# A change to a kernel

A Trainium2 kernel in raw Bass. Each change is traced through the code before it is run; then its result is given, and at the end why.

## The inputs

From the reference program:

~~~python
kernel_name = 'mk_vit_tower_postln_d1_tok_img768_r4_ba472e'
~~~

The reference program's inputs, by name, type and shape:

~~~text
x: float32 [16, 3, 112, 112]
L0_tok_W: float32 [192, 768]
L0_tok_b: float32 [192]
L0_attn_Wq: float32 [192, 192]
L0_attn_Wk: float32 [192, 192]
L0_attn_Wv: float32 [192, 192]
L0_attn_Wu: float32 [192, 192]
L0_attn_Wg: float32 [36, 192]
L0_attn_Wo: float32 [192, 192]
L0_attn_prior_mu: float32 [1, 1, 12, 16]
L0_attn_prior_log_tau: float32 [1, 1, 12, 1]
L0_ffn_gate_weight: float32 [16, 192]
L0_ffn_Wg: float32 [16, 768, 192]
L0_ffn_Wu: float32 [16, 768, 192]
L0_ffn_Wd: float32 [16, 192, 768]
L0_ffn_Ws_g: float32 [384, 192]
L0_ffn_Ws_u: float32 [384, 192]
L0_ffn_Ws_d: float32 [192, 384]
~~~

## The kernel

This version passes the check below. Parts that the changes do not touch are left out, as marked.

~~~python
from contextlib import ExitStack
import concourse.bass as bass
from concourse import mybir
ALU = mybir.AluOpType
ACT = mybir.ActivationFunctionType
AX_X = mybir.AxisListType.X
F32 = mybir.dt.float32
I32 = mybir.dt.int32
U32 = mybir.dt.uint32
F32R = mybir.dt.float32r
IMAGES, PATCH, SIDE = 16, 16, 7
L = SIDE * SIDE
TOKENS = IMAGES * L
PIX = 3 * PATCH * PATCH
D = 192
H, DH = 12, 16
TT = 2 * L
NT = TOKENS // TT
KX = PIX // 128
KP = KX // 2
DK = D // 2
KA, KB = 128, D - 128
E = 16
CAP = -(-TOKENS * 2 // E)
F = 4 * D
FK = F // 128
FS = F // 2
FSK = FS // 128
HALF = TOKENS // 2
QUART = HALF // 2
ROUNDS = -(-CAP // 8)
YT = 112
NY = TOKENS // YT
NY_DVE = 4
FH = FK // 2
WG, WB, WD, WE = 0, 2 * F, 3 * F, 3 * F + FK * D
EPS = 1e-5
Y_BANKS = (0, 1, 2, 5, 7, 3, 4)
RING = 4
WRING = 5
SBUFS = 3
SMALL = 4
HP = 32
HG, HR = 3, 4
NH = NT // 2
SEQ = (0, 2, 1, 3, 4, 6, 5, 7)
WARM = 4
C_ID, C_TRI, C_REV = 0, 128, 128 + TT
C_SLO = C_REV + CAP
C_SHI = C_SLO + 128
C_COS = C_SHI + 128
C_SIN = C_COS + DH
C_T = C_SIN + DH
C_RT = C_T + 1
C_NRT = C_RT + 1
C_EPS = C_NRT + 1
C_RTB = C_EPS + 1
C_N = C_RTB + NH * H
P_BA, P_BB, P_TAU, P_N = 0, 1, 2, 2 + H
QK, VU = 2 * D, 2 * D + 2 * H
def build(nc, x, w_patch, w_proj, w_o, params, mu, consts, token_no, w_gate, w_exp, ws_gu, ws_d, out):
    h1_dram = nc.dram_tensor("h1_rows", (TOKENS, D + KB), F32, kind="Internal").ap()
    y_dram = nc.dram_tensor("y_rows", (TOKENS, D), F32, kind="Internal").ap()
    with ExitStack() as ctx:
        def sb(name, shape, dt=F32):
            return ctx.enter_context(nc.sbuf_tensor(name, shape, dt))
        def sem(name):
            return ctx.enter_context(nc.semaphore(name))
        banks = [ctx.enter_context(nc.psum_tensor(f"banks{2 * i}{2 * i + 1}", [128, 2, 512], F32)) for i in range(4)]
        bank = [banks[i // 2][:, i % 2, :] for i in range(8)]
        cst = sb("cst", [128, C_N])
        wgate_sb = sb("wgate_sb", [DK, 2, 128])
        h1 = sb("h1", [TT, NT, D])
        h1T = sb("h1T", [DK, 2, TOKENS])
        w_sb = sb("w_sb", [128, WRING, WE])
        wsgu_sb = sb("wsgu_sb", [DK, 2, 2 * FS])
        wsd_sb = sb("wsd_sb", [128, FSK, D])
        rank_in = sb("rank_in", [64, 3, HALF])
        attention = ctx.enter_context(ExitStack())
        def sa(name, shape, dt=F32):
            return attention.enter_context(nc.sbuf_tensor(name, shape, dt))
# ... lines 82 to 85 left out
        qk = sa("qk", [TT, NT, 2 * H * HP])
        qkT = sa("qkT", [128, 2, 2, HG * TT])
# ... lines 88 to 108 left out
        def sproj(name, shape, dt=F32):
            return projections.enter_context(nc.sbuf_tensor(name, shape, dt))
        x_sb = sproj("x_sb", [128, 2, KX, HALF])
        warm = sproj("warm", [128, HALF])
        wp_sb = sproj("wp_sb", [128, KX, D])
# ... lines 114 to 121 left out
        o_var = sa("o_var", [TT, SMALL, 3 * H])
        o_n = sa("o_n", [TT, SMALL, D])
        oT = sa("oT", [DK, 2, 2 * TT])
# ... lines 125 to 153 left out
        consts_in, par_in, rest_in, wo_in, ws_in, mu_in_row = (sem(n) for n in (
            "consts_in", "par_in", "rest_in", "wo_in", "ws_in", "mu_in_row"))
        proj_in = [sem(f"proj_in{c}") for c in range(2)]
        wp_in = [sem(f"wp_in{c}") for c in range(KP)]
        x_in = [[sem(f"x_in{h}{c}") for c in range(KP)] for h in range(2)]
# ... lines 159 to 163 left out
        qk_psum, vug_psum, qk_read, qk_ready, vug_ready, sq_ready, n2_ready, usum_done, u_read, s_ready, s_all = (
            sem(n) for n in ("qk_psum", "vug_psum", "qk_read", "qk_ready", "vug_ready", "sq_ready", "n2_ready",
                             "usum_done", "u_read", "s_ready", "s_all"))
# ... lines 167 to 170 left out
        qkT_psum, qkT_ready, score_done, p_ready, v3_zero, v3_ready, att_psum, mix_ready = (sem(n) for n in (
            "qkT_psum", "qkT_ready", "score_done", "p_ready", "v3_zero", "v3_ready", "att_psum", "mix_ready"))
        att_ready, osq_ready, ovar_ready, ostd_ready, on_ready, oT_psum, oT_ready, wo_done = (sem(n) for n in (
            "att_ready", "osq_ready", "ovar_ready", "ostd_ready", "on_ready", "oT_psum", "oT_ready", "wo_done"))
# ... lines 175 to 182 left out
        pick_ready, row_ready, score_ready, shared_y, base_ready, base_added, base_out, y_add, y_in = (
            sem(n) for n in ("pick_ready", "row_ready", "score_ready", "shared_y", "base_ready", "base_added",
                             "base_out", "y_add", "y_in"))
# ... lines 186 to 193 left out
        ident = cst[:, C_ID:C_ID + 128]
# ... lines 195 to 197 left out
        eps = cst[0:TT, C_EPS:C_EPS + 1]
# ... lines 199 to 207 left out
        def pair_tiles(p):
            return slice(SEQ[2 * p], SEQ[2 * p + 1] + 1, 2)
        def of_tile(j):
            return slice(j * TT, (j + 1) * TT)
        def r_bank(j):
            return bank[6 + j % 2]
        def m_bank(g):
            return bank[(2, 7)[g]]
        block = ctx.enter_context(nc.Block())
        @block.sync
        def _(sp):
            for c in range(KP):
                sp.dma_start(wp_sb[:, 2 * c:2 * c + 2, :], w_patch[:, 2 * c:2 * c + 2, :]).then_inc(wp_in[c], 16)
                sp.dma_start(x_sb[:, 0, 2 * c:2 * c + 2, :], x[0, c]).then_inc(x_in[0][c], 16)
            for part in (1, 0):
                sp.dma_start(wproj_sb[:, part, :], w_proj[part]).then_inc(proj_in[part], 16)
            for c in range(KP):
                sp.dma_start(x_sb[:, 1, 2 * c:2 * c + 2, :], x[1, c]).then_inc(x_in[1][c], 16)
            sp.wait_ge(tau_ready, 1)
            sp.dma_start(vug[TT:TT + 1, :, D:2 * D], mu_row[:, :].rearrange("p (o d) -> p o d", o=1)
                         .broadcast_to([1, NT, D])).then_inc(mu_in_row, 16)
            sp.dma_start(wo_sb[:, :, :], w_o).then_inc(wo_in, 16)
            sp.dma_start(wgate_sb[:, :, :], w_gate).then_inc(rest_in, 16)
            sp.dma_start(wsgu_sb[:, :, :], ws_gu).then_inc(ws_in, 16)
            sp.dma_start(wsd_sb[:, :, :], ws_d).then_inc(ws_in, 16)
            for e in range(WRING):
                sp.dma_start(w_sb[:, e, :], w_exp[e]).then_inc(w_in[e], 16)
            for j in range(NT):
                sp.wait_ge(h1_ready, j + 1)
                sp.dma_start(h1_dram[j * TT:(j + 1) * TT, 0:D], h1[:, j, :]).then_inc(h1_out, 16)
                sp.dma_start(h1_dram[j * TT:(j + 1) * TT, D:D + KB], h1[:, j, KA:D]).then_inc(h1_out, 16)
            sp.dma_start(token_sb[:, :], token_no).then_inc(tokens_in, 16)
            sp.wait_ge(base_added, 1)
            sp.dma_start(y_dram.rearrange("(j p) d -> p j d", j=NT), y_base[:, 1, :, :]).then_inc(base_out, 16)
            for e in range(WRING, E):
                sp.wait_ge(down_done, e - WRING + 1)
                sp.dma_start(w_sb[:, e % WRING, :], w_exp[e]).then_inc(w_in[e % WRING], 16)
            sp.wait_ge(y_add, 16 * (E - 2))
            sp.dma_start(y[:, :, :], y_dram.rearrange("(p t) d -> p t d", t=NY)).then_inc(y_in, 16)
            out_rows = out.rearrange("(p t) d -> p t d", t=NY)
            for part, done in ((slice(0, NY_DVE), y_norm), (slice(NY_DVE, NY), y_norm_act)):
                sp.wait_ge(done, part.stop - part.start)
                sp.dma_start(out_rows[:, part, :], y_n[:, part, :]).then_inc(y_out, 16)
            sp.wait_ge(y_out, 32)
        @block.tensor
        def _(pe):
            pe.wait_ge(warm_ready, 1)
            for n in range(WARM):
                pe.matmul(bank[2][0:TT, 0:HALF], warm[:, 0:TT], warm[:, :], start=True, stop=True)
            def keep_busy(n):
                for _ in range(n):
                    pe.matmul(bank[2][0:TT, 0:HALF], cst[:, 0:TT], cst[:, 0:HALF], start=True, stop=True)
            def embed_a(h, c):
                if h and c == 0:
                    pe.wait_ge(h0A_ready, h)
                pe.wait_ge(x_in[h][c], 16)
                if h == 0:
                    pe.wait_ge(wp_in[c], 16)
                for k in (2 * c, 2 * c + 1):
                    last = pe.matmul(bank[0][:, 0:HALF], wp_sb[:, k, 0:KA], x_sb[:, h, k, :],
                                     start=(k == 0), stop=(k == KX - 1))
                if c == KP - 1:
                    last.then_inc(emb_a_done, 1)
            def embed_b(h):
                if h:
                    pe.wait_ge(h0B_ready, h)
                for c in range(KX):
                    if c % 2 == 0:
                        pe.wait_ge(x_in[h][c // 2], 16)
                        if h == 0:
                            pe.wait_ge(wp_in[c // 2], 16)
                    for q in range(2):
                        last = pe.matmul(bank[1][q * KB:(q + 1) * KB, 0:QUART], wp_sb[:, c, KA:D],
                                         x_sb[:, h, c, q * QUART:(q + 1) * QUART], start=(c == 0), stop=(c == KX - 1))
                        if c == KX - 1:
                            last.then_inc(emb_b_done, 1)
            parts = ((0, 0, QK), (1, QK, VU))
            def project_low(p):
                g, c0 = p // 2, p % 2 * TT
                pe.wait_ge(h0B_ready, g + 1)
                if p:
                    pe.wait_ge(qk_read, 2 * p)
                    pe.wait_ge(vug_ready, 2 * p)
                for b, w0, n in parts:
                    if p == 0 and b == 0:
                        pe.wait_ge(proj_in[1], 16)
                    if p == 0 and b == 1:
                        pe.wait_ge(wv_ready, 1)
                    for q in range(2):
                        rows = slice(q * KB, (q + 1) * KB)
                        pe.matmul(bank[4 + 2 * q + b][0:TT, 0:n], h0TB[rows, g, c0:c0 + TT],
                                  wproj_sb[rows, 1, w0:w0 + n], start=True, stop=False)
            def project(n):
                j, q = SEQ[n], n % 2
                if q == 0:
                    pe.wait_ge(h0A_ready, n // 4 + 1)
                for b, w0, cs in parts:
                    if n == 0 and b == 0:
                        pe.wait_ge(proj_in[0], 16)
                    if n == 0 and b == 1:
                        pe.wait_ge(wv_ready, 2)
                    pe.matmul(bank[4 + 2 * q + b][0:TT, 0:cs], h0TA[:, of_tile(j)], wproj_sb[:, 0, w0:w0 + cs],
                              start=False, stop=True).then_inc((qk_psum, vug_psum)[b], 1)
            def sum_u(p):
                pe.wait_ge(vug_ready, 2 * p + 2)
                if p == 0:
                    pe.wait_ge(mu_in_row, 16)
                else:
                    pe.wait_ge(u_read, p)
                for q in range(2):
                    last = pe.matmul(bank[3 if p < 3 else 7][0:TT, q * D:(q + 1) * D], tri_mu,
                                     vug[:, SEQ[2 * p + q], D:2 * D], start=True, stop=True)
                last.then_inc(usum_done, 1)
            def turn_s(g):
                pe.wait_ge(s_all, g + 1)
                pe.transpose(m_bank(g)[0:NT * H, 0:TT], es_s[:, 1, :], ident[0:TT, 0:TT]).then_inc(sT_psum, 1)
            def turn_es(g):
                pe.wait_ge(sT_exp, g + 1)
                pe.transpose(m_bank(g)[0:TT, 128:128 + NT * H], sT[:, 2, :], ident[0:NT * H, 0:NT * H])\
                    .then_inc(es_psum, 1)
            def sum_es(g):
                pe.wait_ge(es_ready, g + 1)
                pe.matmul(m_bank(g)[0:TT, 256:256 + 2 * NH * H].rearrange("p (a b) -> p a b", a=2), tri,
                          es_s[:, :, cols(g)], start=True, stop=True).then_inc(cum_done, 1)
            def turn_qk(i):
                if i == 0:
                    pe.wait_ge(h0A_ready, 2)
                    pe.wait_ge(h0B_ready, 2)
                elif i == 1:
                    pe.wait_ge(qk_read, NT - 1)
                    pe.wait_ge(vug_ready, NT - 1)
                else:
                    pe.wait_ge(p_ready, 2 * i)
                pe.wait_ge(qk_ready, SEQ.index(i) + 1)
                for c in range(2 * HG):
                    last = pe.transpose(bank[4 * (i == 1) + c // HG][:, c % HG * TT:(c % HG + 1) * TT], qk[:, i, c * 128:(c + 1) * 128],
                                        ident[0:TT, 0:TT])
                last.then_inc(qkT_psum, 1)
            def scores(i):
                pe.wait_ge(qkT_ready, i + 1)
                if i == 0:
                    pe.wait_ge(cum_read, 1)
                    pe.wait_ge(u_read, 3)
                if i == 1:
                    pe.wait_ge(p_ready, 2)
                if i >= 3:
                    pe.wait_ge(oT_ready, i - 2)
                if i >= 5:
                    pe.wait_ge(h1T_ready, i - 4)
                for g in range(HG):
                    for r in range(HR):
                        rows = slice(r * HP, (r + 1) * HP)
                        last = pe.matmul(bank[r][0:TT, g * TT:(g + 1) * TT], qkT[rows, i % 2, 1, g * TT:(g + 1) * TT],
                                         qkT[rows, i % 2, 0, g * TT:(g + 1) * TT], start=True, stop=True)
                        if g == HG - 1:
                            last.then_inc(score_done, 1)
            def attend(j):
                pe.wait_ge(p_ready, 2 * (j + 1))
                pe.wait_ge(v3_ready, j + 1)
                if j == 0:
                    pe.wait_ge(qk_read, NT)
                    pe.wait_ge(vug_ready, NT)
                    pe.wait_ge(v3_zero, 1)
                else:
# ... lines 372 to 374 left out
                    last = pe.matmul(bank[4 + g][0:TT, at:at + 6 * DH],
                                     pT[:, j % 2, h % HR, h // HR * TT:(h // HR + 1) * TT],
                                     v3[:, j % 2, h * 3 * DH:(h + 2) * 3 * DH], start=True, stop=True)
                last.then_inc(att_psum, 1)
            def turn_o(j):
                pe.wait_ge(on_ready, j + 1)
                pe.wait_ge(p_ready, 2 * min(j + 3, NT))
                if j >= 1:
                    pe.wait_ge(oT_ready, j)
                for c in range(2):
                    last = pe.transpose(bank[2][0:DK, c * TT:(c + 1) * TT], o_n[:, j % SMALL, c * DK:(c + 1) * DK],
                                        ident[0:TT, 0:TT])
                last.then_inc(oT_psum, 1)
            def project_o(j):
                pe.wait_ge(oT_ready, j + 1)
                if j == 0:
                    pe.wait_ge(qk_read, NT)
                if j == 1:
                    pe.wait_ge(cum_read, 2)
# ... lines 394 to 402 left out
                pe.matmul(r_bank(j)[0:TT, D - 128:D], h0TB[:, j // NH, c0:c0 + TT],
                          cst[:, (C_SLO, C_SHI)[q]:(C_SLO, C_SHI)[q] + 128], start=False, stop=True).then_inc(wo_done, 1)
            def turn_h1(j):
                pe.wait_ge(h1_ready, j + 1)
                pe.wait_ge(p_ready, 2 * min(j + 5, NT))
                if j >= 1:
                    pe.wait_ge(h1T_ready, j)
                for c in range(2):
                    last = pe.transpose(bank[3][0:DK, c * TT:(c + 1) * TT], h1[:, j, c * DK:(c + 1) * DK],
                                        ident[0:TT, 0:TT])
                last.then_inc(h1T_psum, 1)
            def logits(j):
                pe.wait_ge(h1T_ready, j + 1)
                pe.wait_ge(h1_ready, min(j + 2, NT))
                for c in range(2):
                    last = pe.matmul(r_bank(j + 1)[:, D:D + TT], wgate_sb[:, c, :], h1T[:, c, of_tile(j)],
                                     start=(c == 0), stop=(c == 1))
                last.then_inc(logit_psum, 1)
            def shared_part(m, part):
                n, f = divmod(m, FSK)
                f0 = part * FS + f * 128
                for c in range(2):
                    last = pe.matmul(bank[4 * part + m % 2][:, 0:HALF], wsgu_sb[:, c, f0:f0 + 128],
                                     h1T[:, c, n * HALF:(n + 1) * HALF], start=(c == 0), stop=(c == 1))
                if part:
                    last.then_inc(shared_gu, 1)
            def shared(m):
# ... lines 430 to 432 left out
                shared_part(m, 1)
            def shared_down(j):
                pe.wait_ge(hs_ready, FSK if j < NT // 2 else 2 * FSK - 1)
                if j >= NT // 2:
                    pe.wait_ge(hs_last, 1)
                if j >= 2:
                    pe.wait_ge(base_ready, j - 1)
                else:
                    pe.wait_ge(logit_ready, NT)
                for f in range(FSK):
                    last = pe.matmul(bank[6 + j % 2][0:TT, 0:D], hsT[:, f, j * TT:(j + 1) * TT], wsd_sb[:, f, :],
                                     start=(f == 0), stop=(f == FSK - 1))
                last.then_inc(shared_y, 1)
            embed_a(0, 0)
            embed_a(0, 1)
            embed_b(0)
            embed_a(0, 2)
            project_low(0)
            project(0)
            project(1)
            for c in range(KP):
                embed_a(1, c)
            pe.wait_ge(consts_in, 16)
            sum_u(0)
            project_low(1)
            project(2)
            project(3)
            embed_b(1)
            sum_u(1)
            project_low(2)
            project(4)
            project(5)
            turn_s(0)
            turn_qk(0)
# ... lines 467 to 471 left out
            sum_es(0)
            scores(0)
            turn_qk(1)
            sum_u(3)
            pe.wait_ge(wo_in, 16)
            pe.wait_ge(rest_in, 16)
            for i in range(1, NT):
                scores(i)
                attend(i - 1)
                if i == 1:
                    turn_s(1)
                if i == 2:
                    turn_es(1)
                if i == 3:
                    sum_es(1)
                if i + 1 < NT:
                    turn_qk(i + 1)
                if i >= 2:
                    turn_o(i - 2)
                if i >= 3:
                    project_o(i - 3)
                if i >= 4:
                    turn_h1(i - 4)
                if i >= 5:
                    logits(i - 5)
            attend(NT - 1)
            turn_o(NT - 2)
            project_o(NT - 3)
            turn_h1(NT - 4)
# ... lines 501 to 507 left out
            logits(NT - 4)
            project_o(NT - 1)
            pe.wait_ge(mix_ready, NT)
            shared_part(0, 1)
            turn_h1(NT - 2)
            logits(NT - 3)
            turn_h1(NT - 1)
            logits(NT - 2)
            logits(NT - 1)
            pe.wait_ge(h1T_ready, NT)
            shared_part(1, 0)
            shared_part(1, 1)
            keep_busy(2)
            for m in range(2, 2 * FSK - 2):
                shared(m)
            shared_down(0)
            shared_down(1)
# ... lines 525 to 528 left out
            keep_busy(3)
            pe.wait_ge(top_ready, 1)
            pe.transpose(bank[3][0:CAP, 0:48], top_val[:, 0:CAP], ident[0:48, 0:48])
            pe.transpose(bank[3][0:CAP, 48:96], top_row[:, :], ident[0:48, 0:48]).then_inc(top_psum, 1)
            pe.wait_ge(topT_ready, 1)
            pe.matmul(bank[2][0:CAP, 0:2 * E], rev, top_T[:, :, 32:48], start=True, stop=True).then_inc(rev_psum, 1)
            for j in range(NT // 2, NT - 1):
                shared_down(j)
            def turn_x(e):
                pe.wait_ge(xg_in[e % RING], 16 * (e // RING + 1))
                if e >= 1:
                    pe.wait_ge(xT_ready, e)
                for c in range(2):
                    last = pe.transpose(bank[4][0:KA, c * CAP:(c + 1) * CAP], xg[:, e % RING, c * KA:(c + 1) * KA],
                                        ident[0:CAP, 0:CAP])
                last.then_inc(x_psum, 1)
# ... lines 545 to 566 left out
                for f in range(FK):
                    last = pe.matmul(bank[5 + e % 2][0:CAP, 0:D],
                                     hidT[:, e % 2, f // FH, f % FH * CAP:(f % FH + 1) * CAP],
                                     w_sb[:, e % WRING, WD + f * D:WD + (f + 1) * D],
                                     start=(f == 0), stop=(f == FK - 1))
                last.then_inc(down_done, 1)
            pe.wait_ge(base_ready, NT - 1)
            turn_x(0)
            shared_down(NT - 1)
            pe.wait_ge(row_ready, 1)
            for e in range(E):
                pe.wait_ge(w_in[e % WRING], 16 * (e // WRING + 1))
                pe.wait_ge(xT_ready, e + 1)
                gate_up_low(e)
                gate_up(e, 0)
# ... lines 582 to 587 left out
            pe.wait_ge(place_ready, 2)
            pe.wait_ge(base_ready, NT)
            pe.wait_ge(o_hi_ready, 1)
            for t in range(NY):
# ... lines 592 to 598 left out
            for t in range(NY):
                pe.matmul(bank[Y_BANKS[t]][0:YT, 0:D], place[:, t * YT:(t + 1) * YT], o_exp[:, (E - 1) % 2, :],
                          start=False, stop=True).then_inc(last_psum, 1)
        @block.scalar
        def _(act):
            act.dma_start(par[:, :], params).then_inc(par_in, 16)
            act.dma_start(mu_in[:, :], mu).then_inc(par_in, 16)
            act.dma_start(cst[:, :], consts).then_inc(consts_in, 16)
            def embedded_a(h):
                act.wait_ge(emb_a_done, h + 1)
                if h == 0:
                    act.wait_ge(par_in, 32)
                act.activation(h0TA[:, h * HALF:(h + 1) * HALF], bank[0][:, 0:HALF], ACT.Identity,
                               bias=par[:, P_BA:P_BA + 1]).then_inc(h0A_ready, 1)
            def copy_vug(n):
                act.wait_ge(vug_psum, n + 1)
                act.copy(vug[0:TT, SEQ[n], :], bank[5 + 2 * (n % 2)][0:TT, 0:VU]).then_inc(vug_ready, 1)
            def square(n):
                act.wait_ge(qk_ready, n + 1)
                if n >= 4:
                    act.wait_ge(n2_ready, n // 2 - 1)
                act.activation(heads(squares[:, n // 2 % 2, n % 2, :], 2 * H),
                               heads(qk[:, SEQ[n], :], 2 * H)[:, :, 0:DH], ACT.Square).then_inc(sq_ready, 1)
            def root_norm(g):
                act.wait_ge(n2_clip, g + 1)
                act.activation(rnorm[:, tiles(g), :], norm2[:, tiles(g), :], ACT.Sqrt).then_inc(norm_sqrt, 1)
            def tanh_gates(g):
                act.wait_ge(vug_ready, NH * (g + 1))
                act.activation(gates[:, tiles(g), :], vug[0:TT, tiles(g), 2 * D:VU], ACT.Tanh, scale=0.5)\
                    .then_inc(gate_ready, 1)
            def exp_s(g):
                act.wait_ge(sT_sub, g + 1)
                act.activation(sT[:, 2, :], sT[:, 1, :], ACT.Exp).then_inc(sT_exp, 1)
            def copy_qkT(i):
                act.wait_ge(qkT_psum, i + 1)
                if i >= 2:
                    act.wait_ge(score_done, HR * (i - 1))
                act.copy(qkT[:, i % 2, :, :], banks[2 * (i == 1)][:, :, 0:HG * TT]).then_inc(qkT_ready, 1)
            def square_o(j):
                act.wait_ge(att_ready, j + 1)
                if j >= 2:
                    act.wait_ge(ovar_ready, j - 1)
                act.activation(o_sq[:, j % 2, :], o_att[:, j % SMALL, :], ACT.Square).then_inc(osq_ready, 1)
            def root_o(j):
                act.wait_ge(ovar_ready, j + 1)
                act.activation(o_var[:, j % SMALL, H:2 * H], o_var[:, j % SMALL, 0:H], ACT.Sqrt, bias=eps,
                               scale=1.0 / DH).then_inc(ostd_ready, 1)
            def copy_oT(j):
                act.wait_ge(oT_psum, j + 1)
                if j >= 2:
                    act.wait_ge(wo_done, j - 1)
                act.copy(oT[:, j % 2, :], bank[2][0:DK, 0:2 * TT]).then_inc(oT_ready, 1)
            def root_r(j):
                act.wait_ge(r1_var, j + 1)
                act.activation(mv1[:, j % SMALL, 2:3], mv1[:, j % SMALL, 1:2], ACT.Sqrt, bias=eps).then_inc(r1_std, 1)
            def normalise_r(j):
                act.wait_ge(r1_ready, j + 1)
                act.activation(h1[:, j, :], r_bank(j)[0:TT, 0:D], ACT.Identity, bias=mv1[:, j % SMALL, 4:5],
                               scale=mv1[:, j % SMALL, 3:4]).then_inc(h1_ready, 1)
            def copy_h1T(j):
                act.wait_ge(h1T_psum, j + 1)
                act.copy(h1T[:, :, of_tile(j)], bank[3][0:DK, 0:2 * TT].rearrange("p (c t) -> p c t", c=2))\
                    .then_inc(h1T_ready, 1)
            def copy_logits(j):
                act.wait_ge(logit_psum, j + 1)
                rows = slice(j // NH * 32, j // NH * 32 + 32)
                act.copy(rank_in[rows, 0, of_tile(j % NH)], r_bank(j + 1)[rows, D:D + TT]).then_inc(logit_ready, 1)
            def silu_shared(m):
                act.wait_ge(shared_gu, m + 1)
# ... lines 668 to 689 left out
            square(4)
            square(5)
            copy_vug(6)
            copy_vug(7)
            square(6)
            copy_qkT(1)
            square(7)
            tanh_gates(1)
            for i in range(1, NT + 4):
                if i >= 4:
                    root_r(i - 4)
                if i == 2:
                    root_norm(1)
                if 2 <= i < NT + 2:
                    root_o(i - 2)
                if i >= 4:
                    normalise_r(i - 4)
                if i + 1 < NT:
                    copy_qkT(i + 1)
                if i == 1:
                    exp_s(1)
                if 2 <= i < NT + 2:
                    copy_oT(i - 2)
                if i >= 4:
                    copy_h1T(i - 4)
                if i >= 5:
                    copy_logits(i - 5)
                if i <= NT:
                    square_o(i - 1)
            copy_logits(NT - 1)
            def copy_base(j):
                act.wait_ge(shared_y, j + 1)
                act.copy(y_base[:, 0, j, :], bank[6 + j % 2][0:TT, 0:D]).then_inc(base_ready, 1)
            for m in range(2 * FSK):
                silu_shared(m)
# ... lines 725 to 727 left out
            act.wait_ge(top_psum, 1)
            act.copy(top_T[:, :, :].rearrange("p a b -> p (a b)"), bank[3][0:CAP, 0:96]).then_inc(topT_ready, 1)
            act.wait_ge(pick_ready, 1)
            act.activation(score[:, :], pick[:, 0, :], ACT.Sigmoid).then_inc(score_ready, 1)
            for j in range(NT // 2, NT - 1):
                copy_base(j)
            def copy_xT(e):
                act.wait_ge(x_psum, e + 1)
                if e >= 2:
                    act.wait_ge(gu_done, 2 * (e - 1))
                act.copy(xT[:, e % 2, :], bank[4][0:KA, 0:2 * CAP]).then_inc(xT_ready, 1)
            def silu_gate(e, h):
                act.wait_ge(gu_done, 2 * e + h + 1)
                if e >= 1:
                    act.wait_ge(h_ready, 2 * (e - 1) + h + 1)
                act.activation(silu_g[:, h, :], bank[2 * h][:, 0:FH * CAP], ACT.Silu).then_inc(silu_ready, 1)
            copy_xT(0)
            copy_base(NT - 1)
            for e in range(E):
                silu_gate(e, 0)
                silu_gate(e, 1)
                if e + 1 < E:
                    copy_xT(e + 1)
            act.wait_ge(out_ready, E - 1)
            act.copy(o_hi[:, :], o_exp[:, (E - 2) % 2, :]).then_inc(o_hi_ready, 1)
            act.wait_ge(y_var, 1)
            act.activation(std2[:, 1, :], std2[:, 0, :], ACT.Sqrt).then_inc(y_std, 1)
            act.wait_ge(y_rstd, 1)
            for t in range(NY_DVE, NY):
# ... lines 757 to 759 left out
        def _(pool):
            pool.memset(qk[:, :, :], 0.0).then_inc(qk_zero, 1)
            pool.wait_ge(qk_zero, 1)
            def add_rope(n):
# ... lines 764 to 794 left out
            def clip_norm(g):
                pool.wait_ge(n2_ready, 2 * g + 2)
                pool.tensor_scalar(norm2[:, tiles(g), :], norm2[:, tiles(g), :], 1e-24, None, ALU.max).then_inc(n2_clip, 1)
# ... lines 798 to 823 left out
            pool.memset(v3[:, :, H * 3 * DH:], 0.0).then_inc(v3_zero, 1)
            spread_v(0)
            gate_parts(0)
            add_rope(7)
            spread_v(1)
            for j in range(NT):
                sum_mix(j)
                if j == 0:
                    clip_norm(1)
                if j == 1:
                    scale_v(1)
                    gate_parts(1)
                if j + 2 < NT:
                    spread_v(j + 2)
            for m in range(2 * FSK - 1):
                n, f = divmod(m, FSK)
# ... lines 840 to 864 left out
        def _(dve):
# ... lines 866 to 908 left out
            def sum_squares(p):
                dve.wait_ge(sq_ready, 2 * p + 2)
                dve.tensor_reduce(norm2[:, pair_tiles(p), :],
                                  squares[:, p % 2, :, :].rearrange("p j (h e) -> p j h e", e=DH), AX_X, ALU.add)\
                    .then_inc(n2_ready, 1)
            def dot_u(p):
                dve.wait_ge(usum_done, p + 1)
                dve.tensor_tensor(u_bar[:, :, :], bank[3 if p < 3 else 7][0:TT, 0:2 * D].rearrange("p (j d) -> p j d", j=2),
                                  vug[0:TT, pair_tiles(p), D:2 * D], ALU.mult).then_inc(u_read, 1)
                dve.wait_ge(u_read, p + 1)
                dve.tensor_reduce(s_raw[:, pair_tiles(p), :], u_bar[:, :, :].rearrange("p j (h e) -> p j h e", e=DH),
                                  AX_X, ALU.add).then_inc(s_ready, 1)
            def scale_s(g):
                dve.wait_ge(s_ready, 2 * g + 2)
                dve.tensor_tensor(by_tile(es_s[:, 1, cols(g)]), s_raw[:, tiles(g), :],
                                  tau[:, 2, :].rearrange("p (o h) -> p o h", o=1).broadcast_to([TT, NH, H]), ALU.mult)\
                    .then_inc(s_all, 1)
            def shift_s(g):
                dve.wait_ge(sT_psum, g + 1)
                sT_ps = m_bank(g)[0:NT * H, 0:TT].rearrange("p (i l) -> p i l", i=2)
                link(dve.tensor_reduce(s_max[:, :], sT_ps, AX_X, ALU.max))
                dve.tensor_tensor(sT[:, 1, :].rearrange("p (i l) -> p i l", i=2), sT_ps,
                                  s_max[:, :].rearrange("p (i o) -> p i o", o=1).broadcast_to([NT * H, 2, L]),
                                  ALU.subtract).then_inc(sT_sub, 1)
            def copy_es(g):
                dve.wait_ge(es_psum, g + 1)
                at = 128 + g * NH * H
                dve.tensor_copy(es_s[:, 0, cols(g)], m_bank(g)[0:TT, at:at + NH * H]).then_inc(es_ready, 1)
            def invert_norm(g):
                dve.wait_ge(norm_sqrt, g + 1)
                dve.reciprocal(norm2[:, tiles(g), :], rnorm[:, tiles(g), :]).then_inc(norm_ready, 1)
            def copy_cum(g):
                dve.wait_ge(cum_done, g + 1)
                dve.tensor_copy(cum[:, :, cols(g)], m_bank(g)[0:TT, 256:256 + 2 * NH * H]
                                .rearrange("p (a b) -> p a b", a=2)).then_inc(cum_read, 1)
            def coefficients(g):
                a, c1, e, b, d, sums = (small[:, n, cols(g)] for n in (0, 2, 3, 4, 5, 6))
                dve.wait_ge(cum_read, g + 1)
                link(dve.tensor_scalar(sums, cum[:, 0, cols(g)], 1e-12, None, ALU.add))
                dve.reciprocal(b, sums)
                dve.wait_ge(parts_ready, g + 1)
                link(dve.tensor_tensor(d, coef[:, cols(g), 1], cum[:, 1, cols(g)], ALU.mult))
                dve.tensor_tensor(coef[:, cols(g), 0], a, b, ALU.mult)
                dve.scalar_tensor_tensor(coef[:, cols(g), 2], d, nrt, e, ALU.mult, ALU.subtract).then_inc(coef_ready, 1)
            def mask(i):
                dve.wait_ge(score_done, HR * (i + 1))
                if i >= 2:
                    dve.wait_ge(att_psum, i - 1)
                for b in range(2):
                    dve.tensor_tensor(pT[:, i % 2, 2 * b:2 * b + 2, :].rearrange("p r (g t) -> p r g t", g=HG),
                                      banks[b][0:TT, :, 0:HG * TT].rearrange("p r (g t) -> p r g t", g=HG),
                                      tri.rearrange("p (r g t) -> p r g t", r=1, g=1).broadcast_to([TT, 2, HG, TT]),
                                      ALU.mult).then_inc(p_ready, 1)
# ... lines 962 to 972 left out
            def variance_o(j):
                dve.wait_ge(osq_ready, j + 1)
                dve.tensor_reduce(o_var[:, j % SMALL, 0:H], heads(o_sq[:, j % 2, :]), AX_X, ALU.add).then_inc(ovar_ready, 1)
            def normalise_o(j):
                dve.wait_ge(ostd_ready, j + 1)
                link(dve.reciprocal(o_var[:, j % SMALL, 2 * H:3 * H], o_var[:, j % SMALL, H:2 * H]))
                if j >= SMALL:
                    dve.wait_ge(oT_psum, j - SMALL + 1)
                dve.tensor_tensor(heads(o_n[:, j % SMALL, :]), heads(o_att[:, j % SMALL, :]),
                                  o_var[:, j % SMALL, 2 * H:3 * H].rearrange("p (h o) -> p h o", o=1)
                                  .broadcast_to([TT, H, DH]), ALU.mult).then_inc(on_ready, 1)
            def variance_r(j):
                dve.wait_ge(wo_done, j + 1)
                link(dve.bn_stats(bn1[:, j % SMALL, :], r_bank(j)[0:TT, 0:D]))
                dve.bn_aggr(mv1[:, j % SMALL, 0:2], bn1[:, j % SMALL, :]).then_inc(r1_var, 1)
            def scale_r(j):
                dve.wait_ge(r1_std, j + 1)
                link(dve.reciprocal(mv1[:, j % SMALL, 3:4], mv1[:, j % SMALL, 2:3]))
                dve.scalar_tensor_tensor(mv1[:, j % SMALL, 4:5], mv1[:, j % SMALL, 0:1], -1.0, mv1[:, j % SMALL, 3:4],
                                         ALU.mult, ALU.mult).then_inc(r1_ready, 1)
# ... lines 993 to 1010 left out
            sum_squares(2)
            dot_u(2)
            copy_es(0)
            rope(6)
            copy_cum(0)
            rope(7)
            for i in range(NT + 4):
                if i >= 4:
                    scale_r(i - 4)
                if 3 <= i < NT + 2:
                    normalise_o(i - 2)
                if i < NT:
                    mask(i)
                if i == 2:
                    normalise_o(0)
                if i == 0:
                    dot_u(3)
                    scale_s(1)
                if i == 1:
                    coefficients(0)
                if i == 2:
                    invert_norm(1)
                if 1 <= i <= NT:
                    combine(i - 1)
                if i == 1:
                    sum_squares(3)
                    shift_s(1)
                if i == 2:
                    copy_es(1)
                if i == 3:
                    copy_cum(1)
                    coefficients(1)
                if 3 <= i < NT + 3:
                    variance_r(i - 3)
                if 1 <= i <= NT:
                    variance_o(i - 1)
            dve.wait_ge(logit_ready, NT)
            def left(n):
                return rank_in[0:48, n % 3, :]
            def find(n):
                eight = slice(8 * n, 8 * n + 8)
                return dve.max_index(top_idx[:, eight], top_val[:, eight], left(n))
# ... lines 1053 to 1148 left out
def layouts(i):
    import numpy as np
    def halves(w):
        return w.reshape(2, DK, -1).transpose(1, 0, 2)
# ... lines 1153 to 1163 left out
    params[:, P_BB] = np.concatenate([b[KA:D], b[KA:D]])
    params[:, P_TAU:P_TAU + H] = i["L0_attn_prior_log_tau"].reshape(1, H)
    a["params"] = params
    a["mu"] = i["L0_attn_prior_mu"].reshape(1, D)
    a["consts"] = constants()
    a["token_no"] = np.broadcast_to(np.arange(TOKENS, dtype=np.float32).reshape(YT, NY).T.reshape(-1), (CAP, TOKENS))
    a["w_gate"] = halves(np.concatenate([i["L0_ffn_gate_weight"]] * 8).T)
    w = np.empty((E, 128, WE), np.float32)
    for part, name in enumerate(("L0_ffn_Wg", "L0_ffn_Wu")):
        t = i[name].transpose(0, 2, 1)
        w[:, :, WG + part * F:WG + (part + 1) * F] = t[:, 0:KA, :]
        w[:, part * KB:(part + 1) * KB, WB:WD] = t[:, KA:D, :]
    w[:, :, WD:WE] = i["L0_ffn_Wd"].reshape(E, D, FK, 128).transpose(0, 3, 2, 1).reshape(E, 128, FK * D)
# ... lines 1177 to 1180 left out
def kernel(**inputs):
# ... lines 1182 to 1186 left out
    args = [nc.dram_tensor(k, v.shape, mybir.dt.from_np(v.dtype), kind="ExternalInput").ap() for k, v in arrays.items()]
    out = nc.dram_tensor("out", (TOKENS, D), F32, kind="ExternalOutput").ap()
# ... lines 1189 to 1192 left out
~~~

## The check

Each version is built for the chip and then run in the instruction-level simulator with its race detector on. The run must end, and the outputs must be finite and agree with the reference within bounds. A version can fail by a data race, a semaphore race, a deadlock, NaN or inf, wrong values, a read of memory that it has not written, or a refusal by the build. The simulator fills memory that was never written with NaN and refuses most reads of bytes that still belong to an earlier tile.

## Change 1, to the kernel above

~~~diff
--- before.py
+++ after.py
@@ -44,7 +44,8 @@
 HG, HR = 3, 4
 NH = NT // 2
 SEQ = (0, 2, 1, 3, 4, 6, 5, 7)
-WARM = 4
+WARM = 2
+QKT_BANKS = {1: 4, 2: 6}
 C_ID, C_TRI, C_REV = 0, 128, 128 + TT
 C_SLO = C_REV + CAP
 C_SHI = C_SLO + 128
@@ -69,7 +70,7 @@
         banks = [ctx.enter_context(nc.psum_tensor(f"banks{2 * i}{2 * i + 1}", [128, 2, 512], F32)) for i in range(4)]
         bank = [banks[i // 2][:, i % 2, :] for i in range(8)]
         cst = sb("cst", [128, C_N])
-        wgate_sb = sb("wgate_sb", [DK, 2, 128])
+        wgate_sb = sb("wgate_sb", [DK, 2, 64])
         h1 = sb("h1", [TT, NT, D])
         h1T = sb("h1T", [DK, 2, TOKENS])
         w_sb = sb("w_sb", [128, WRING, WE])
@@ -221,6 +222,7 @@
                 sp.dma_start(x_sb[:, 0, 2 * c:2 * c + 2, :], x[0, c]).then_inc(x_in[0][c], 16)
             for part in (1, 0):
                 sp.dma_start(wproj_sb[:, part, :], w_proj[part]).then_inc(proj_in[part], 16)
+            sp.dma_start(cst[:, :], consts).then_inc(consts_in, 16)
             for c in range(KP):
                 sp.dma_start(x_sb[:, 1, 2 * c:2 * c + 2, :], x[1, c]).then_inc(x_in[1][c], 16)
             sp.wait_ge(tau_ready, 1)
@@ -254,9 +256,9 @@
             pe.wait_ge(warm_ready, 1)
             for n in range(WARM):
                 pe.matmul(bank[2][0:TT, 0:HALF], warm[:, 0:TT], warm[:, :], start=True, stop=True)
-            def keep_busy(n):
+            def keep_busy(n, b=2):
                 for _ in range(n):
-                    pe.matmul(bank[2][0:TT, 0:HALF], cst[:, 0:TT], cst[:, 0:HALF], start=True, stop=True)
+                    pe.matmul(bank[b][0:TT, 0:HALF], cst[:, 0:TT], cst[:, 0:HALF], start=True, stop=True)
             def embed_a(h, c):
                 if h and c == 0:
                     pe.wait_ge(h0A_ready, h)
@@ -268,18 +270,15 @@
                                      start=(k == 0), stop=(k == KX - 1))
                 if c == KP - 1:
                     last.then_inc(emb_a_done, 1)
-            def embed_b(h):
-                if h:
+            def embed_b(h, c):
+                if h and c == 0:
                     pe.wait_ge(h0B_ready, h)
-                for c in range(KX):
-                    if c % 2 == 0:
-                        pe.wait_ge(x_in[h][c // 2], 16)
-                        if h == 0:
-                            pe.wait_ge(wp_in[c // 2], 16)
+                pe.wait_ge(x_in[h][c], 16)
+                for k in (2 * c, 2 * c + 1):
                     for q in range(2):
-                        last = pe.matmul(bank[1][q * KB:(q + 1) * KB, 0:QUART], wp_sb[:, c, KA:D],
-                                         x_sb[:, h, c, q * QUART:(q + 1) * QUART], start=(c == 0), stop=(c == KX - 1))
-                        if c == KX - 1:
+                        last = pe.matmul(bank[1][q * KB:(q + 1) * KB, 0:QUART], wp_sb[:, k, KA:D],
+                                         x_sb[:, h, k, q * QUART:(q + 1) * QUART], start=(k == 0), stop=(k == KX - 1))
+                        if k == KX - 1:
                             last.then_inc(emb_b_done, 1)
             parts = ((0, 0, QK), (1, QK, VU))
             def project_low(p):
@@ -320,6 +319,8 @@
                 last.then_inc(usum_done, 1)
             def turn_s(g):
                 pe.wait_ge(s_all, g + 1)
+                if g:
+                    pe.wait_ge(qkT_ready, 3)
                 pe.transpose(m_bank(g)[0:NT * H, 0:TT], es_s[:, 1, :], ident[0:TT, 0:TT]).then_inc(sT_psum, 1)
             def turn_es(g):
                 pe.wait_ge(sT_exp, g + 1)
@@ -336,21 +337,25 @@
                 elif i == 1:
                     pe.wait_ge(qk_read, NT - 1)
                     pe.wait_ge(vug_ready, NT - 1)
+                elif i == 2:
+                    pe.wait_ge(qk_read, NT)
+                    pe.wait_ge(vug_ready, NT)
+                    pe.wait_ge(u_read, 4)
                 else:
                     pe.wait_ge(p_ready, 2 * i)
                 pe.wait_ge(qk_ready, SEQ.index(i) + 1)
                 for c in range(2 * HG):
-                    last = pe.transpose(bank[4 * (i == 1) + c // HG][:, c % HG * TT:(c % HG + 1) * TT], qk[:, i, c * 128:(c + 1) * 128],
-                                        ident[0:TT, 0:TT])
+                    last = pe.transpose(bank[QKT_BANKS.get(i, 0) + c // HG][:, c % HG * TT:(c % HG + 1) * TT],
+                                        qk[:, i, c * 128:(c + 1) * 128], ident[0:TT, 0:TT])
                 last.then_inc(qkT_psum, 1)
             def scores(i):
                 pe.wait_ge(qkT_ready, i + 1)
                 if i == 0:
                     pe.wait_ge(cum_read, 1)
                     pe.wait_ge(u_read, 3)
-                if i == 1:
-                    pe.wait_ge(p_ready, 2)
-                if i >= 3:
+                if i in (1, 2):
+                    pe.wait_ge(p_ready, 2 * i)
+                if i >= 4:
                     pe.wait_ge(oT_ready, i - 2)
                 if i >= 5:
                     pe.wait_ge(h1T_ready, i - 4)
@@ -378,11 +383,13 @@
                 last.then_inc(att_psum, 1)
             def turn_o(j):
                 pe.wait_ge(on_ready, j + 1)
-                pe.wait_ge(p_ready, 2 * min(j + 3, NT))
-                if j >= 1:
+                if j == 0:
+                    pe.wait_ge(qkT_ready, 3)
+                else:
+                    pe.wait_ge(p_ready, 2 * min(j + 3, NT))
                     pe.wait_ge(oT_ready, j)
                 for c in range(2):
-                    last = pe.transpose(bank[2][0:DK, c * TT:(c + 1) * TT], o_n[:, j % SMALL, c * DK:(c + 1) * DK],
+                    last = pe.transpose(bank[2 if j else 6][0:DK, c * TT:(c + 1) * TT], o_n[:, j % SMALL, c * DK:(c + 1) * DK],
                                         ident[0:TT, 0:TT])
                 last.then_inc(oT_psum, 1)
             def project_o(j):
@@ -415,7 +422,7 @@
                 pe.wait_ge(h1T_ready, j + 1)
                 pe.wait_ge(h1_ready, min(j + 2, NT))
                 for c in range(2):
-                    last = pe.matmul(r_bank(j + 1)[:, D:D + TT], wgate_sb[:, c, :], h1T[:, c, of_tile(j)],
+                    last = pe.matmul(r_bank(j + 1)[0:64, D:D + TT], wgate_sb[:, c, :], h1T[:, c, of_tile(j)],
                                      start=(c == 0), stop=(c == 1))
                 last.then_inc(logit_psum, 1)
             def shared_part(m, part):
@@ -444,8 +451,10 @@
                                      start=(f == 0), stop=(f == FSK - 1))
                 last.then_inc(shared_y, 1)
             embed_a(0, 0)
+            embed_b(0, 0)
             embed_a(0, 1)
-            embed_b(0)
+            embed_b(0, 1)
+            embed_b(0, 2)
             embed_a(0, 2)
             project_low(0)
             project(0)
@@ -457,7 +466,8 @@
             project_low(1)
             project(2)
             project(3)
-            embed_b(1)
+            for c in range(KP):
+                embed_b(1, c)
             sum_u(1)
             project_low(2)
             project(4)
@@ -475,23 +485,29 @@
             sum_u(3)
             pe.wait_ge(wo_in, 16)
             pe.wait_ge(rest_in, 16)
-            for i in range(1, NT):
+            scores(1)
+            turn_qk(2)
+            attend(0)
+            turn_s(1)
+            scores(2)
+            attend(1)
+            turn_qk(3)
+            turn_es(1)
+            scores(3)
+            turn_o(0)
+            attend(2)
+            sum_es(1)
+            turn_qk(4)
+            project_o(0)
+            turn_o(1)
+            for i in range(4, NT):
                 scores(i)
                 attend(i - 1)
-                if i == 1:
-                    turn_s(1)
-                if i == 2:
-                    turn_es(1)
-                if i == 3:
-                    sum_es(1)
                 if i + 1 < NT:
                     turn_qk(i + 1)
-                if i >= 2:
-                    turn_o(i - 2)
-                if i >= 3:
-                    project_o(i - 3)
-                if i >= 4:
-                    turn_h1(i - 4)
+                turn_o(i - 2)
+                project_o(i - 3)
+                turn_h1(i - 4)
                 if i >= 5:
                     logits(i - 5)
             attend(NT - 1)
@@ -511,11 +527,11 @@
             shared_part(0, 1)
             turn_h1(NT - 2)
             logits(NT - 3)
+            shared_part(1, 0)
             turn_h1(NT - 1)
             logits(NT - 2)
             logits(NT - 1)
             pe.wait_ge(h1T_ready, NT)
-            shared_part(1, 0)
             shared_part(1, 1)
             keep_busy(2)
             for m in range(2, 2 * FSK - 2):
@@ -532,8 +548,9 @@
             pe.transpose(bank[3][0:CAP, 48:96], top_row[:, :], ident[0:48, 0:48]).then_inc(top_psum, 1)
             pe.wait_ge(topT_ready, 1)
             pe.matmul(bank[2][0:CAP, 0:2 * E], rev, top_T[:, :, 32:48], start=True, stop=True).then_inc(rev_psum, 1)
-            for j in range(NT // 2, NT - 1):
+            for j in range(NT // 2, NT):
                 shared_down(j)
+            keep_busy(2, 0)
             def turn_x(e):
                 pe.wait_ge(xg_in[e % RING], 16 * (e // RING + 1))
                 if e >= 1:
@@ -570,9 +587,7 @@
                                      w_sb[:, e % WRING, WD + f * D:WD + (f + 1) * D],
                                      start=(f == 0), stop=(f == FK - 1))
                 last.then_inc(down_done, 1)
-            pe.wait_ge(base_ready, NT - 1)
             turn_x(0)
-            shared_down(NT - 1)
             pe.wait_ge(row_ready, 1)
             for e in range(E):
                 pe.wait_ge(w_in[e % WRING], 16 * (e // WRING + 1))
@@ -603,7 +618,6 @@
         def _(act):
             act.dma_start(par[:, :], params).then_inc(par_in, 16)
             act.dma_start(mu_in[:, :], mu).then_inc(par_in, 16)
-            act.dma_start(cst[:, :], consts).then_inc(consts_in, 16)
             def embedded_a(h):
                 act.wait_ge(emb_a_done, h + 1)
                 if h == 0:
@@ -633,7 +647,7 @@
                 act.wait_ge(qkT_psum, i + 1)
                 if i >= 2:
                     act.wait_ge(score_done, HR * (i - 1))
-                act.copy(qkT[:, i % 2, :, :], banks[2 * (i == 1)][:, :, 0:HG * TT]).then_inc(qkT_ready, 1)
+                act.copy(qkT[:, i % 2, :, :], banks[QKT_BANKS.get(i, 0) // 2][:, :, 0:HG * TT]).then_inc(qkT_ready, 1)
             def square_o(j):
                 act.wait_ge(att_ready, j + 1)
                 if j >= 2:
@@ -647,7 +661,7 @@
                 act.wait_ge(oT_psum, j + 1)
                 if j >= 2:
                     act.wait_ge(wo_done, j - 1)
-                act.copy(oT[:, j % 2, :], bank[2][0:DK, 0:2 * TT]).then_inc(oT_ready, 1)
+                act.copy(oT[:, j % 2, :], bank[2 if j else 6][0:DK, 0:2 * TT]).then_inc(oT_ready, 1)
             def root_r(j):
                 act.wait_ge(r1_var, j + 1)
                 act.activation(mv1[:, j % SMALL, 2:3], mv1[:, j % SMALL, 1:2], ACT.Sqrt, bias=eps).then_inc(r1_std, 1)
@@ -693,25 +707,31 @@
             copy_vug(7)
             square(6)
             copy_qkT(1)
+            copy_qkT(2)
             square(7)
             tanh_gates(1)
-            for i in range(1, NT + 4):
-                if i >= 4:
-                    root_r(i - 4)
-                if i == 2:
-                    root_norm(1)
-                if 2 <= i < NT + 2:
+            exp_s(1)
+            act.activation(o_var[:, SMALL - 1, 0:1], eps, ACT.Sqrt)
+            square_o(0)
+            root_o(0)
+            copy_qkT(3)
+            square_o(1)
+            copy_oT(0)
+            root_o(1)
+            root_norm(1)
+            copy_qkT(4)
+            copy_oT(1)
+            square_o(2)
+            for i in range(4, NT + 4):
+                root_r(i - 4)
+                if i < NT + 2:
                     root_o(i - 2)
-                if i >= 4:
-                    normalise_r(i - 4)
+                normalise_r(i - 4)
                 if i + 1 < NT:
                     copy_qkT(i + 1)
-                if i == 1:
-                    exp_s(1)
-                if 2 <= i < NT + 2:
+                if i < NT + 2:
                     copy_oT(i - 2)
-                if i >= 4:
-                    copy_h1T(i - 4)
+                copy_h1T(i - 4)
                 if i >= 5:
                     copy_logits(i - 5)
                 if i <= NT:
@@ -731,6 +751,7 @@
             act.activation(score[:, :], pick[:, 0, :], ACT.Sigmoid).then_inc(score_ready, 1)
             for j in range(NT // 2, NT - 1):
                 copy_base(j)
+            copy_base(NT - 1)
             def copy_xT(e):
                 act.wait_ge(x_psum, e + 1)
                 if e >= 2:
@@ -742,7 +763,6 @@
                     act.wait_ge(h_ready, 2 * (e - 1) + h + 1)
                 act.activation(silu_g[:, h, :], bank[2 * h][:, 0:FH * CAP], ACT.Silu).then_inc(silu_ready, 1)
             copy_xT(0)
-            copy_base(NT - 1)
             for e in range(E):
                 silu_gate(e, 0)
                 silu_gate(e, 1)
@@ -827,10 +847,10 @@
             add_rope(7)
             spread_v(1)
             for j in range(NT):
+                if j == 2:
+                    clip_norm(1)
                 sum_mix(j)
-                if j == 0:
-                    clip_norm(1)
-                if j == 1:
+                if j == 2:
                     scale_v(1)
                     gate_parts(1)
                 if j + 2 < NT:
@@ -1014,36 +1034,41 @@
             rope(6)
             copy_cum(0)
             rope(7)
-            for i in range(NT + 4):
-                if i >= 4:
-                    scale_r(i - 4)
-                if 3 <= i < NT + 2:
+            mask(0)
+            dot_u(3)
+            scale_s(1)
+            mask(1)
+            coefficients(0)
+            combine(0)
+            shift_s(1)
+            mask(2)
+            variance_o(0)
+            combine(1)
+            normalise_o(0)
+            mask(3)
+            copy_es(1)
+            sum_squares(3)
+            variance_o(1)
+            combine(2)
+            normalise_o(1)
+            invert_norm(1)
+            copy_cum(1)
+            variance_r(0)
+            variance_o(2)
+            for i in range(4, NT + 4):
+                scale_r(i - 4)
+                if i < NT + 2:
                     normalise_o(i - 2)
                 if i < NT:
                     mask(i)
-                if i == 2:
-                    normalise_o(0)
-                if i == 0:
-                    dot_u(3)
-                    scale_s(1)
-                if i == 1:
-                    coefficients(0)
-                if i == 2:
-                    invert_norm(1)
-                if 1 <= i <= NT:
+                if i <= NT:
                     combine(i - 1)
-                if i == 1:
-                    sum_squares(3)
-                    shift_s(1)
-                if i == 2:
-                    copy_es(1)
-                if i == 3:
-                    copy_cum(1)
+                if i < NT + 3:
+                    variance_r(i - 3)
+                if i <= NT:
+                    variance_o(i - 1)
+                if i == 4:
                     coefficients(1)
-                if 3 <= i < NT + 3:
-                    variance_r(i - 3)
-                if 1 <= i <= NT:
-                    variance_o(i - 1)
             dve.wait_ge(logit_ready, NT)
             def left(n):
                 return rank_in[0:48, n % 3, :]
@@ -1167,7 +1192,7 @@
     a["mu"] = i["L0_attn_prior_mu"].reshape(1, D)
     a["consts"] = constants()
     a["token_no"] = np.broadcast_to(np.arange(TOKENS, dtype=np.float32).reshape(YT, NY).T.reshape(-1), (CAP, TOKENS))
-    a["w_gate"] = halves(np.concatenate([i["L0_ffn_gate_weight"]] * 8).T)
+    a["w_gate"] = halves(np.concatenate([i["L0_ffn_gate_weight"]] * 4).T)
     w = np.empty((E, 128, WE), np.float32)
     for part, name in enumerate(("L0_ffn_Wg", "L0_ffn_Wu")):
         t = i[name].transpose(0, 2, 1)
~~~

### Trace

1. The diff, hunk by hunk.
 - `WARM = 2`, and a new `QKT_BANKS = {1: 4, 2: 6}`.
 - `wgate_sb` shrinks to 64 columns; logits write `r_bank(j + 1)[0:64, ...]`; the host repeats the gate weight 4 times.
 - The `cst` DMA moves from the ACT queue to the SP queue, on the same `consts_in`.
 - `keep_busy` gains a bank argument.
 - `embed_b(h, c)` is split per chunk; its `wp_in` waits are deleted; the calls interleave with `embed_a`.
 - `turn_s(1)` gains `qkT_ready` 3. `turn_qk(2)` uses banks 6 and 7 with new waits. `scores(2)` and `scores(3)` change waits. `turn_o(0)` and `copy_oT(0)` use bank 6.
 - PE, ACT and DVE loops are unrolled up to i = 3 in new orders; Pool's loop stays, with `clip_norm(1)`, `scale_v(1)` and `gate_parts(1)` moved to j == 2; ACT gains a dummy `Sqrt` into `o_var[:, SMALL - 1, 0:1]`.
 - `shared_part(1, 0)` moves up; `shared_down(NT-1)` and `copy_base(NT - 1)` move up; `keep_busy(2, 0)` is added; PE's wait on `base_ready` NT-1 goes.

2. Constants: PIX = 768, so KX = 6, KP = 3; NT = 8, NH = 4, HALF = 392, HR = 4.

3. Gate width. E = 16 and 4 copies give 64 columns, equal to `wgate_sb`'s last dimension. `copy_logits` reads rows 0:32 for j < 4 and 32:64 after, so every row read is written.

4. `cst` on SP. It is issued before `sp.wait_ge(tau_ready, 1)`, so it waits on nothing. PE waits `consts_in` 16 before `sum_u(0)`, and no printed PE read of `cst` precedes that. The dummy reads `eps` after `exp_s(1)`, which waits `sT_sub` 2, from `shift_s(1)`, from `turn_s(1)`, which is behind PE's `consts_in` wait. Covered.

5. `embed_b`. The old body held `if h == 0: pe.wait_ge(wp_in[c // 2], 16)`. Of waits on loads, the new body holds only `pe.wait_ge(x_in[h][c], 16)`. Who now covers `wp_sb`? Only `embed_a(0, c)`, with `pe.wait_ge(wp_in[c], 16)`. The call order on PE is:
 - `embed_a(0, 0)`: waits x_in[0][0], wp_in[0].
 - `embed_b(0, 0)`: k = 0, 1; wp_in[0] already met.
 - `embed_a(0, 1)`: waits x_in[0][1], wp_in[1].
 - `embed_b(0, 1)`: k = 2, 3; wp_in[1] already met.
 - `embed_b(0, 2)`: waits x_in[0][2] only, then reads `wp_sb[:, 4, KA:D]` and `wp_sb[:, 5, KA:D]`.
 - `embed_a(0, 2)`: only here comes the wait on wp_in[2].
So chunk 2 is read before any wait on its load.

6. Could `x_in[0][2]` stand in for `wp_in[2]`? SP issues `wp_sb[:, 4:6, :]` just before `x_sb[:, 0, 4:6, :]`, each with its own semaphore. The Trainium skill's DMA page states that two DMAs of one issuing engine do not complete in FIFO order, and that only the full count of a DMA's own semaphore shows its data landed. That page does describe the semaphore write as strongly ordered behind earlier writes of the same SDMA engine. Both transfers have 128 partitions outermost, so on silicon the order might hold here; but the page's rule to the author is that placing both on one queue is no substitute for the wait. No other printed PE wait before `embed_b(0, 2)` names `wp_in[2]`: `warm_ready`, x_in and wp_in of chunks 0 and 1 are all. The write of `wp_sb` chunk 2 and this read therefore have no semaphore edge. This is a data race in SBUF.

7. Later chunks: `embed_b(1, c)` comes after `embed_a(0, 2)`, so wp_in[2] is met there. Bank 1 accumulation keeps start at k = 0 and stop at k = 5; the interleaved `embed_a` writes bank 0, another zero region.

8. Banks 6 and 7 for `turn_qk(2)`. Projection writes there are read before `qk_read` 8 and `vug_ready` 8; `sum_u(3)` in bank 7 is read before `u_read` 4. `turn_s(1)` writes bank 7 only after `qkT_ready` 3, the copy from banks 6 and 7. `turn_o(0)` in bank 6 waits the same count, and `project_o(0)` follows `oT_ready` 1. Ordered.

9. Banks 0-3. `scores(1)` waits `p_ready` 2 and `scores(2)` waits `p_ready` 4. `scores(3)` waits `qkT_ready` 4, whose `turn_qk(3)` waited `p_ready` 6; bank 2 has no turn_o in it yet. `turn_o(1)` waits `p_ready` 8 before bank 2, and `scores(4)` waits `oT_ready` 2. These close.

10. Deadlock over the new order. ACT sits at `copy_qkT(2)`, needing `qkT_psum` 3; PE reaches it after `scores(1)`, which needs `mask(0)` and `copy_qkT(1)`; `u_read` 4 needs `dot_u(3)`, just after `mask(0)`. `exp_s(1)` needs `shift_s(1)`, `turn_s(1)`, `scale_s(1)`; all precede. `copy_qkT(3)` needs `mask(2)`, which precedes `variance_o(0)`; `root_o(0)` then gets `ovar_ready` 1. `root_norm(1)` needs `clip_norm(1)`, which needs `sum_squares(3)`, after `mask(3)` and `copy_es(1)`; `scores(3)` and `turn_es(1)` precede on PE. `copy_oT(1)` needs `normalise_o(1)`, which needs `root_o(1)`, earlier on ACT. No cycle in the printed waits; bodies of `combine`, `sum_mix`, `spread_v`, `scale_v` and `gate_parts` are left out.

11. The dummy Sqrt writes slot 3 of `o_var`, shape [TT, 1] against `eps` [TT, 1]. `variance_o(3)` overwrites it after `osq_ready` 4, raised by a later ACT instruction; ACT is strict FIFO. Harmless.

12. Tail. `shared_down(7)` waits `base_ready` 6, so `copy_base(5)` has freed bank 7. ACT runs `copy_base(7)` before `copy_xT(0)`, so `xT_ready` covers banks 6 and 7 for later expert writes, replacing the deleted PE wait. `keep_busy(2, 0)` writes bank 0 after the shared reads that `hs_last` covers. `shared_part(1, 0)` reads tiles 0-3 of `h1T` and writes bank 1; its neighbouring waits are partly left out.

13. Weighing. Bank moves, semaphore counts and the new issue orders hold as printed. The one uncovered access is step 5's: `embed_b(0, 2)` reads `wp_sb` chunks 4 and 5 before `wp_in[2]` is waited. It occurs early and in every schedule as a missing edge, although the bytes will usually have landed, so values need not be wrong. The forecast is a report by the race detector; the remaining chance of passing is that same-queue DMAs count as ordered there.

Verdict before the run: it fails with a data race (chance of passing: 22 in 100).

### Result

The version passed the check. It also gave the right result on a Trainium2 chip.

## Why change 1 passed

A near version deadlocked:

~~~text
DeadlockException: Deadlock detected!
simulate(): machine quiescent with 35 timeline(s) still parked — deadlock:
  core 0 I-1590: parked on SemWait { wait: SyncWait { sync_type: semaphore, id: 174, ant_name: Some("h1T_psum"), wait_mode: sem_ge_imm, wait_value: Some(1), wait_reg: None }, receive_overhead_ns: 8 }
  core 0 I-1984: parked on SemWait { wait: SyncWait { sync_type: semaphore, id: 161, ant_name: Some("mix_ready"), wait_mode: sem_ge_imm, wait_value: Some(5), wait_reg: None }, receive_overhead_ns: 35 }
[cut]
~~~

From that version to this one:

~~~diff
--- before.py
+++ after.py
@@ -1053,4 +1053,5 @@
             normalise_o(1)
             invert_norm(1)
+            copy_cum(1)
             variance_r(0)
             variance_o(2)
@@ -1068,5 +1069,4 @@
                     variance_o(i - 1)
                 if i == 4:
-                    copy_cum(1)
                     coefficients(1)
             dve.wait_ge(logit_ready, NT)
~~~

The new DVE order could most easily have broken at the `cum_read` loop. `sum_es(1)` puts the cumulative sums in `m_bank(1)`, `bank[7]`, which is also `r_bank(1)`. So `project_o(1)` holds PE with `pe.wait_ge(cum_read, 2)`, and only `copy_cum(1)` raises that count to 2.

This version issues `copy_cum(1)` before `variance_r(0)`. Its input needs `sum_es(1)`, which PE issues before `project_o(0)`, and `copy_es(1)` is earlier still on DVE. So `cum_read` 2 does not depend on `project_o(1)`.

The near version put `copy_cum(1)` under `if i == 4:`, behind `variance_r(1)`, whose `dve.wait_ge(wo_done, j + 1)` needs 2. That increment comes from `project_o(1)`, which waits for `copy_cum(1)`: a cycle. PE stops before `turn_h1(0)`, which fits the timeline parked on `h1T_psum` 1, likely `copy_h1T(0)`. PE also never reaches `attend(4)`, likely why `mix_ready` 5 is not met. The printed part of the message does not name the pair.

The rule comes from the code: on an in-order queue, the increment a wait needs must not stand behind an instruction that needs that wait's result.

The trace in hindsight. Step 6 went wrong. It called the missing `wp_in[2]` wait "no semaphore edge", and step 13 made it the forecast. Step 6 itself cited the deciding rule: the Trainium skill's DMA page says a semaphore increment lands only after every earlier write of that SDMA engine. SP issues the `wp_sb` load of chunk 2 just before the `x_sb` load, and both destinations have 128 partitions, which gives 16 engines each when the source's slowest dimension also divides by 16. Then `x_in[0][2]` at 16 implies that the weights landed. The page's "not FIFO" warning concerns DMAs with different engine counts, and its advice to wait concerns a dependent DMA. The layout of `x` is not printed; the simulator and the chip both gave the right result.

Step 10 declared "No cycle in the printed waits" without visiting `pe.wait_ge(cum_read, 2)` in `project_o(1)`, which is printed. Its verdict was right, but the tightest loop went unchecked.

To carry over. When instructions are reordered on several in-order queues, trace each PSUM-reuse wait, such as `cum_read`, to the instruction that increments it and see what stands ahead of that. A later load's full semaphore can cover an earlier load if both are on one queue and the later load uses every SDMA engine the earlier one used.
